# A change to a kernel

A Trainium2 kernel in Tile. Each change is traced through the code before it is run; then its result is given, and at the end why.

## The inputs

The reference program's inputs, by name, type and shape:

~~~text
L0_attn_inputs: float32 [8, 1024, 128]
L0_attn_ln_gamma: float32 [128]
L0_attn_ln_beta: float32 [128]
L0_attn_Wq: float32 [16, 16]
L0_attn_bq: float32 [16]
L0_attn_Wk: float32 [16, 16]
L0_attn_bk: float32 [16]
L0_attn_Wv: float32 [16, 16]
L0_attn_bv: float32 [16]
L0_attn_Wp: float32 [16, 16]
L0_attn_u_bias: float32 [8, 16]
L0_attn_v_bias: float32 [8, 16]
L0_attn_Wo: float32 [128, 128]
L0_attn_bo: float32 [128]
L0_ffn_Wr1: float32 [128, 64]
L0_ffn_br1: float32 [64]
L0_ffn_ln_scale: float32 [64]
L0_ffn_ln_bias: float32 [64]
L0_ffn_Wr2: float32 [64, 8]
L0_ffn_br2: float32 [8]
L0_ffn_W1: float32 [8, 128, 1024]
L0_ffn_b1: float32 [8, 1024]
L0_ffn_W2: float32 [8, 512, 128]
L0_ffn_b2: float32 [8, 128]
~~~

## The kernel

This version passes the check below. Parts that the changes do not touch are left out, as marked.

~~~python
import math
from contextlib import ExitStack
import numpy as np
import concourse.bass as bass
import concourse.bass_types as bass_types
import concourse.tile as tile
from concourse import mybir
from concourse.masks import make_identity
from concourse._compat import with_exitstack
F32 = mybir.dt.float32
BF16 = mybir.dt.bfloat16
I32 = mybir.dt.int32
AF = mybir.ActivationFunctionType
ALU = mybir.AluOpType
AX = mybir.AxisListType
PSUM = bass.MemoryType.PSUM
P = 128
NB, S, D = 8, 1024, 128
H, DH = 8, 16
HG = 4
NG = H // HG
NT = S // P
NTT = NB * NT
QB = 512
NQ = S // QB
TQ = QB // P
NE, FF = 8, 512
NFC = FF // P
DR = 64
BT = 256
HB = BT // P
NPAIR = 2 * NB * S
NBLK = NPAIR // BT + NE - 1
REG = NB * S
XW = D + 2
# ... lines 36 to 57 stand in the diff
        for d in range(DH):
            cst[DH * h + d, C_PPAD + 128 * g + 32 * j + d] = 1.0
        for f in range(DH // 2):
# ... lines 61 to 97 stand in the diff
    x_v = a["inputs"].rearrange("b (n p) e -> p (b n) e", p=P)
    out_v = out.rearrange("b (n p) e -> p (b n) e", p=P)
    keep = ctx.enter_context(tc.tile_pool(name="keep", bufs=1))
    dram = ctx.enter_context(tc.tile_pool(name="dram", bufs=1, space=bass.MemoryType.DRAM))
    xs = dram.tile([NE * REG + P, XW], F32, name="xs")
    ys = dram.tile([NPAIR + NBLK * BT, D], F32, name="ys")
    xall = keep.tile([P, NTT, D], F32, name="xall")
    for b in range(NB):
        nc.sync.dma_start(xall[:, b * NT:(b + 1) * NT, :], x_v[:, b * NT:(b + 1) * NT, :])
    ident = keep.tile([P, P], F32, name="ident")
    make_identity(nc, ident)
    ones = keep.tile([P, P], F32, name="ones")
    nc.gpsimd.memset(ones, 1.0)
    wr1_sb = keep.tile([P, DR], F32, name="wr1_sb")
    wr2_sb = keep.tile([DR, NE], F32, name="wr2_sb")
# ... lines 113 to 119 stand in the diff
    def rsqrt(pool, r, var, eps, tag):
        v = pool.tile([P, NTT], F32, name=f"rv_{tag}", tag="rs_v")
        nc.vector.tensor_scalar(v, var, float(eps), None, ALU.add)
        s = pool.tile([P, NTT], F32, name=f"rs_{tag}", tag="rs_s")
        nc.scalar.activation(s, v, AF.Sqrt)
        nc.vector.reciprocal(r, s)
        nc.vector.tensor_tensor(s, r, r, ALU.mult)
        nc.vector.tensor_tensor(s, s, v, ALU.mult)
        nc.vector.tensor_scalar(s, s, -0.5, 1.5, ALU.mult, ALU.add)
        nc.vector.tensor_tensor(r, r, s, ALU.mult)
    def moments(pool, mv, src, n):
        st = pool.tile([P, 6], F32, name=f"st_{n}", tag="bnst")
        nc.vector.bn_stats(st, src)
        nc.vector.bn_aggr(mv[:, n, :], st)
    def col(mv, k):
        return mv[:, :, k:k + 1].rearrange("p n o -> p (n o)")
    with ExitStack() as at:
        acst = at.enter_context(tc.tile_pool(name="acst", bufs=1))
# ... lines 138 to 156 stand in the diff
            m = acst.tile([P, width], BF16, name=name)
            nc.gpsimd.memset(m, 0.0)
# ... lines 159 to 174 stand in the diff
            sb = sp.tile([DH, 3], F32, name="sb")
            for i, n in enumerate(("bq", "bk", "bv")):
                nc.scalar.dma_start(sb[:, i:i + 1], a[n].rearrange("(p o) -> p o", o=1))
            rep = sp.tile([DH, P], F32, name="rep")
            nc.scalar.dma_start(rep, a["rep"])
            uv = sp.tile([P, 2], F32, name="uv")
            for i, n in enumerate(("u_bias", "v_bias")):
# ... lines 182 to 199 stand in the diff
                nc.gpsimd.dma_start(lns[:, i:i + 1], a[n].rearrange("(p o) -> p o", o=1))
            nc.gpsimd.dma_start(lt, a["lt"])
            nc.gpsimd.dma_start(rev, a["rev"])
            pr = bank("pr")
            nc.tensor.matmul(pr[:, 0:64], lhsT=rep, rhs=small.rearrange("p w d -> p (w d)"), start=True, stop=True)
            nc.tensor.matmul(pr[:, 64:67], lhsT=rep, rhs=sb, start=True, stop=True)
# ... lines 206 to 215 stand in the diff
                    rp[:, DH * i:DH * i + DH].unsqueeze(1).to_broadcast([P, n, DH]),
# ... lines 217 to 222 stand in the diff
                    blocks(t[:, :, 0:DH], i, HG * g, HG)
            wq_b = sp.tile([P, H, DH], F32, name="wq_b")
            blocks(wq_b, 0, 0, H)
            wp_b = sp.tile([P, H, DH], F32, name="wp_b")
            blocks(wp_b, 3, 0, H)
            pt = bank("pt")
            nc.tensor.transpose(pt[:, 0:P], wq_b.rearrange("p h d -> p (h d)"), ident)
            wqT = sp.tile([P, P], F32, name="wqT")
            nc.vector.tensor_copy(wqT, pt[:, 0:P])
            bcol = sp.tile([P, 2], F32, name="bcol")
            nc.vector.tensor_tensor(bcol, uv, rp[:, 64:65].to_broadcast([P, 2]), ALU.add)
# ... lines 234 to 255 stand in the diff
            r1b = sp.tile([P, NTT], F32, name="r1b")
            rsqrt(sp, r1, col(mv1, 1), 1e-5, "a")
            nc.vector.tensor_tensor(var2, r1, r1, ALU.mult)
# ... lines 259 to 458 stand in the diff
    widx = fp.tile([P, NBLK], I32, name="widx")
    xidx = fp.tile([P, NBLK, HB], I32, name="xidx")
    yoff = fp.tile([P, NBLK, HB], I32, name="yoff")
    with ExitStack() as ro:
        rk = ro.enter_context(tc.tile_pool(name="rk", bufs=1))
        r2p = ro.enter_context(tc.tile_pool(name="r2p", bufs=2))
        ps_w = ro.enter_context(tc.tile_pool(name="ps_w", bufs=2, space=PSUM))
        ps_n = ro.enter_context(tc.tile_pool(name="ps_n", bufs=2, space=PSUM))
        rows = rk.tile([P, NTT, 2, XW], F32, name="rows")
        dsts = rk.tile([P, NTT, 2], I32, name="dsts")
        nc.gpsimd.iota(dsts, pattern=[[P, NTT], [NB * S, 2]], base=0, channel_multiplier=1)
        nc.vector.tensor_copy(rows[:, :, :, D + 1:XW].bitcast(I32), dsts.unsqueeze(3))
        spare = rk.tile([P, XW], F32, name="spare")
        nc.gpsimd.memset(spare, 0.0)
        nc.sync.dma_start(xs[NE * REG:NE * REG + P, :], spare)
        ltb = rk.tile([P, P], BF16, name="ltb")
        nc.vector.tensor_copy(ltb, lt)
# ... lines 476 to 478 left out
        nc.gpsimd.iota(offs, pattern=[[REG, NE]], base=0, channel_multiplier=0, allow_small_or_imprecise_dtypes=True)
        r2 = rk.tile([P, NTT], F32, name="r2")
        rsqrt(rk, r2, col(mv2, 1), 1e-5, "c")
        hs = rk.tile([P, NTT, DR], F32, name="hs")
        mvh = rk.tile([P, NTT, 2], F32, name="mvh")
        for b in range(NB):
            sl = slice(b * NT, (b + 1) * NT)
            xn = rows[:, sl, 0, 0:D]
            nc.gpsimd.tensor_tensor(xn, xall[:, sl, :], col(mv2, 0)[:, sl].unsqueeze(2).to_broadcast([P, NT, D]), ALU.subtract)
            nc.gpsimd.tensor_tensor(xn, xn, r2[:, sl].unsqueeze(2).to_broadcast([P, NT, D]), ALU.mult)
            nc.vector.tensor_copy(rows[:, sl, 1, 0:D], xn)
            pt = ps_w.tile([P, S], F32, name=f"yt{b}", tag="w")
            for n in range(NT):
                nc.tensor.transpose(pt[:, n * P:(n + 1) * P], rows[:, b * NT + n, 0, 0:D], ident)
            xlT = r2p.tile([P, S], F32, name=f"xlT{b}", tag="xlT")
            nc.scalar.copy(xlT, pt)
# ... lines 495 to 501 stand in the diff
        rsqrt(rk, rh, col(mvh, 1), 1e-6, "d")
        lg = rk.tile([P, NTT, NE], F32, name="lg")
        for b in range(NB):
            sl = slice(b * NT, (b + 1) * NT)
            hb = hs[:, sl, :]
            nc.gpsimd.tensor_tensor(hb, hb, col(mvh, 0)[:, sl].unsqueeze(2).to_broadcast([P, NT, DR]), ALU.subtract)
            nc.gpsimd.tensor_tensor(hb, hb, rh[:, sl].unsqueeze(2).to_broadcast([P, NT, DR]), ALU.mult)
            pt = ps_w.tile([P, S], F32, name=f"ht{b}", tag="w")
            for n in range(NT):
                nc.tensor.transpose(pt[0:DR, n * P:(n + 1) * P], hs[:, b * NT + n, :], ident)
            hT = r2p.tile([DR, S], F32, name=f"hT{b}", tag="hT")
            nc.scalar.activation(hT, pt[0:DR, :], AF.Gelu_apprx_tanh, bias=lns[:, 1:2], scale=lns[:, 0:1])
# ... lines 514 to 520 stand in the diff
        ex = rk.tile([P, NTT, NE], F32, name="ex")
        tt = rk.tile([P, NTT, NE], F32, name="tt")
        ss = [rk.tile([P, NTT, NE], F32, name=f"s{k}") for k in range(2)]
        top = rk.tile([P, NTT], F32, name="top")
        ms = [rk.tile([P, NTT], F32, name=f"m{k}") for k in range(2)]
        nc.vector.tensor_reduce(top, lg, AX.X, ALU.max)
        nc.vector.tensor_tensor(lg, lg, over(top), ALU.subtract)
        nc.scalar.activation(ex, lg, AF.Exp)
        def first(sel, src, m):
            nc.vector.tensor_reduce(m, src, AX.X, ALU.max)
            nc.vector.tensor_tensor(tt, src, over(m), ALU.is_equal)
            nc.vector.tensor_tensor(tt, tt, revb, ALU.mult)
            nc.vector.tensor_reduce(top, tt, AX.X, ALU.max)
            nc.vector.tensor_tensor(sel, tt, over(top), ALU.is_equal)
        first(ss[0], ex, ms[0])
        nc.vector.scalar_tensor_tensor(lg, ss[0], -4.0, ex, ALU.mult, ALU.add)
        first(ss[1], lg, ms[1])
        sel = rk.tile([P, NTT + 1, NE], BF16, name="sel")
        nc.vector.tensor_tensor(sel[:, 0:NTT, :], ss[0], ss[1], ALU.add)
        nc.vector.memset(sel[:, NTT:NTT + 1, :], 0.0)
        nc.vector.tensor_tensor(top, ms[0], ms[1], ALU.add)
        nc.vector.reciprocal(top, top)
        for k in range(2):
            nc.vector.tensor_tensor(rows[:, :, k, D:D + 1], ms[k].unsqueeze(2), top.unsqueeze(2), ALU.mult)
        slot = rk.tile([P, NTT, 2], I32, name="slot")
        for b in range(NB):
            b0 = b * NT
            pr = ps_n.tile([P, NT + 1, NE], F32, name=f"rank{b}", tag="n")
            nc.tensor.matmul(pr[:, 0:NT, :], lhsT=ltb, rhs=sel[:, b0:b0 + NT, :], start=True, stop=False)
            nc.tensor.matmul(pr[:, NT, :], lhsT=ltb, rhs=sel[:, NTT, :], start=False, stop=False)
            for n in range(NT):
                nc.tensor.matmul(pr[:, n + 1:NT + 1, :], lhsT=onesb,
                                 rhs=sel[:, b0 + n:b0 + n + 1, :].to_broadcast([P, NT - n, NE]),
                                 start=False, stop=(n == NT - 1))
            pos = r2p.tile([P, NT + 1, NE], F32, name=f"pos{b}", tag="pos")
            nc.vector.tensor_tensor(pos, pr, offs.unsqueeze(1).to_broadcast([P, NT + 1, NE]), ALU.add)
            nc.vector.tensor_copy(offs, pos[:, NT, :])
            for k in range(2):
                at_ = r2p.tile([P, NT, NE], F32, name=f"at{b}_{k}", tag="at")
                nc.vector.tensor_tensor(at_, pos[:, 0:NT, :], ss[k][:, b0:b0 + NT, :], ALU.mult)
                af = r2p.tile([P, NT], F32, name=f"af{b}_{k}", tag="af")
                nc.vector.tensor_reduce(af, at_, AX.X, ALU.add)
# ... lines 563 to 568 left out
        def tab(pattern, name, base=0, chan=0):
            t = rk.tile([P] + [c for _, c in pattern], F32, name=name)
            nc.gpsimd.iota(t, pattern=pattern, base=base, channel_multiplier=chan, allow_small_or_imprecise_dtypes=True)
            return t
        KB = REG // BT
        steps = tab([[0, NE], [BT, KB]], "steps")
# ... lines 575 to 623 left out
    f2 = ctx.enter_context(tc.tile_pool(name="f2", bufs=2))
    f3 = ctx.enter_context(tc.tile_pool(name="f3", bufs=3))
    ps_h = ctx.enter_context(tc.tile_pool(name="ps_h", bufs=4, space=PSUM))
    ps_x = ctx.enter_context(tc.tile_pool(name="ps_x", bufs=1, space=PSUM))
    ps_y = ctx.enter_context(tc.tile_pool(name="ps_y", bufs=2, space=PSUM))
    ps_t = ctx.enter_context(tc.tile_pool(name="ps_t", bufs=1, space=PSUM))
# ... lines 630 to 636 left out
    def turn_in(i, xb):
        pt = ps_x.tile([P, BT], F32, name=f"xp{i}", tag="x")
        for k in range(HB):
            nc.tensor.transpose(pt[:, k * P:(k + 1) * P], xb[:, k, 0:D], ident)
        xt = f2.tile([P, BT], F32, name=f"xt{i}", tag="xt")
# ... lines 642 to 645 left out
    def hidden(i, wb, xt):
        gt = f2.tile([P, NFC, BT], F32, name=f"gt{i}", tag="gt")
        for c in range(NFC):
            ph = ps_h.tile([P, 2, BT], F32, name=f"h{i}_{c}", tag="h")
# ... lines 650 to 660 left out
        nc.scalar.activation(yb, y, AF.Identity, bias=wb[:, B2_0:B2_0 + 1])
        return i, xb, yb
    def send(i, xb, yb):
        pt = ps_t.tile([P, HB, D], F32, name=f"yp{i}", tag="t")
# ... lines 665 to 668 left out
        to = f3.tile([P, HB], I32, name=f"to{i}", tag="to")
# ... lines 670 to 674 left out
    got = {i: fetch(i) for i in range(2)}
    xts = {0: turn_in(0, got[0][1])}
# ... lines 677 to 689 left out
    for b in range(NB):
        sl = slice(b * NT, (b + 1) * NT)
        yk = []
        for k in range(2):
            t = fin.tile([P, NT, D], F32, name=f"yk{b}_{k}", tag=f"yk{k}")
            r0 = k * NB * S + b * S
# ... lines 696 to 708 left out
    return np.concatenate(parts, axis=2).reshape(NE * P, WW)
_ATTN = ["inputs", "ln_gamma", "ln_beta", "Wq", "bq", "Wk", "bk", "Wv", "bv", "Wp", "u_bias", "v_bias", "Wo", "bo"]
_FFN = ["Wr1", "br1", "ln_scale", "ln_bias", "Wr2", "br2", "W1", "b1", "W2", "b2"]
def kernel(**inputs):
# ... lines 713 to 717 left out
    arrays, aps = {}, {}
    for n, v in given.items():
        v = np.ascontiguousarray(v)
        arrays[f"in_{n}"] = v
        aps[n] = nc.dram_tensor(f"in_{n}", v.shape, mybir.dt.from_np(v.dtype), kind="ExternalInput").ap()
# ... lines 723 to 727 left out
~~~

## The check

Each version is built for the chip and then run in the instruction-level simulator with its race detector on. The run must end, and the outputs must be finite and agree with the reference within bounds. A version can fail by a data race, a semaphore race, a deadlock, NaN or inf, wrong values, a read of memory that it has not written, or a refusal by the build. The simulator fills memory that was never written with NaN and refuses most reads of bytes that still belong to an earlier tile. Tile gives a tile its slot at its first write; tiles of one tag take their slots in the order in which the code first writes them, while other ready work may be reordered; a deadlock over slots is found when the kernel is built.

## Change 1, to the kernel above

~~~diff
--- before.py
+++ after.py
@@ -36,22 +36,23 @@
 WW = 2 * FF + NFC * D + 2 * NFC + 1
 SCALE = 1.0 / math.sqrt(D)
 BIG = -1.0e30
+SBUFS = 15
 C_PPAD, C_RPAD = 0, 256
-C_SEL4, C_SELD, C_BM, C_ONE = 1280, 1284, 1288, 1296
-C_END = 1297
+C_BM, C_ONE, C_BLK, C_SUM = 768, 776, 777, 905
+C_END = 1033
 def _constants():
     div = np.exp(np.arange(0, D, 2, dtype=np.float32) * np.float32(-math.log(10000.0) / D))
     w = div.astype(np.float64)
     cst = np.zeros((P, C_END))
-    tab_c = np.ones((P, NG, S + 1))
-    tab_s = np.zeros((P, NG, S + 1))
-    tab_p = np.zeros((P, NG, S))
-    pos = np.arange(S + 1, dtype=np.float64)
+    tab = np.zeros((NG, P, 3, S))
+    tab_u = np.zeros((NG, P, S))
+    tab[:, :, 0] = 1.0
+    pos = np.arange(S, dtype=np.float64)
     for j in range(HG):
         r = 32 * j
-        cst[r:r + DH, C_SEL4 + j] = 1.0
-        cst[r + DH, C_SELD + j] = 1.0
         cst[r + DH:r + 32, C_ONE] = 1.0
+        cst[r:r + DH, C_BLK + r:C_BLK + r + 32] = 1.0
+        cst[r + DH, C_SUM + r:C_SUM + r + 32] = 1.0
     for h in range(H):
         g, j = divmod(h, HG)
         cst[DH * h:DH * h + DH, C_BM + h] = 1.0
@@ -61,37 +62,43 @@
             wf = w[DH // 2 * h + f]
             a, b = DH * h + 2 * f, DH * h + 2 * f + 1
             ra, rb = 32 * j + DH + 2 * f, 32 * j + DH + 2 * f + 1
-            for kind, delta in ((0, S - 1), (2, -1)):
-                base = C_RPAD + 512 * g + 128 * kind
-                c, s = math.cos(delta * wf), math.sin(delta * wf)
-                cst[a, base + ra], cst[b, base + ra] = c, -s
-                cst[a, base + rb], cst[b, base + rb] = s, c
-                base += 128
-                cst[a, base + rb], cst[b, base + rb] = c, -s
-                cst[a, base + ra], cst[b, base + ra] = s, c
-            tab_c[ra, g] = tab_c[rb, g] = np.cos(pos * wf)
-            tab_s[ra, g] = np.sin(pos * wf)
-            tab_s[rb, g] = -np.sin(pos * wf)
-            tab_p[ra, g] = np.sin(pos[:S] * wf)
-            tab_p[rb, g] = np.cos(pos[:S] * wf)
-    tab_c *= SCALE
-    tab_s *= SCALE
+            base = C_RPAD + 256 * g
+            cst[a, base + ra] = cst[b, base + rb] = 1.0
+            cst[a, base + P + rb] = cst[b, base + P + ra] = 1.0
+            tab[g, [ra, rb], 0] = np.cos(pos * wf)
+            tab[g, ra, 1] = np.sin(pos * wf)
+            tab[g, rb, 1] = -np.sin(pos * wf)
+            tab[g, ra, 2] = np.sin((pos + S - 1) * wf)
+            tab[g, rb, 2] = np.cos((pos + S - 1) * wf)
+            tab_u[g, ra] = np.sin((pos - 1) * wf)
+            tab_u[g, rb] = np.cos((pos - 1) * wf)
+    tab[:, :, 0:2] *= SCALE
     rep = np.zeros((DH, P))
     for h in range(H):
         rep[np.arange(DH), DH * h + np.arange(DH)] = 1.0
     rev = np.tile(NE - np.arange(NE), (P, 1))
-    out = {"cst": cst, "tab_c": tab_c, "tab_s": tab_s, "tab_p": tab_p, "lt": np.triu(np.ones((P, P)), 1), "rep": rep, "rev": rev}
+    out = {"cst": cst, "tab": tab, "tab_u": tab_u, "lt": np.triu(np.ones((P, P)), 1), "rep": rep, "rev": rev}
     return {k: np.ascontiguousarray(v, dtype=np.float32) for k, v in out.items()}
-def _interleave(*gens):
-    live = list(gens)
-    while live:
-        for item in list(live):
-            for _ in range(item[1]):
-                try:
-                    next(item[0])
-                except StopIteration:
-                    live.remove(item)
-                    break
+def _units(qc):
+    d0 = qc * TQ
+    out = []
+    for kt in range(NT):
+        if kt >= d0 + TQ:
+            out.append(([(1, kt, 0, QB)], [(QB - 1, QB, 1, 0)] if kt == d0 + TQ else []))
+        elif kt < d0:
+            out.append(([(0, kt, 0, QB)], []))
+    for i in range(TQ + 1):
+        c = i * P
+        pieces, masks = [], []
+        if i > 0:
+            pieces.append((1, d0 + i - 1, 0, c))
+            lo = max(c - P - 1, 0)
+            masks.append((lo, c, 1, lo - (c - P - 1)))
+        if i < TQ:
+            pieces.append((0, d0 + i, c, QB))
+            masks.append((c, c + P, 0, 0))
+        out.append((pieces, masks))
+    return out
 @with_exitstack
 def kernel_body(ctx: ExitStack, tc: tile.TileContext, a: dict, out: bass.AP):
     nc = tc.nc
@@ -113,7 +120,7 @@
     lns = keep.tile([DR, 2], F32, name="lns")
     lt = keep.tile([P, P], F32, name="lt")
     rev = keep.tile([P, NE], F32, name="rev")
-    rows_bc = keep.tile([P, DH + DR + NE], F32, name="rows_bc")
+    rows_bc = keep.tile([P, DR + NE], F32, name="rows_bc")
     mv1 = keep.tile([P, NTT, 2], F32, name="mv1")
     mv2 = keep.tile([P, NTT, 2], F32, name="mv2")
     r1 = keep.tile([P, NTT], F32, name="r1")
@@ -138,19 +145,14 @@
         ps_sc = at.enter_context(tc.tile_pool(name="ps_sc", bufs=2, space=PSUM))
         ps_ms = at.enter_context(tc.tile_pool(name="ps_ms", bufs=3, space=PSUM))
         ps_av = at.enter_context(tc.tile_pool(name="ps_av", bufs=1, space=PSUM))
-        def wide(name):
-            return ps_sc.tile([P, 2, QB], F32, name=name, tag="sc")
         def bank(name):
             return ps_ms.tile([P, QB], F32, name=name, tag="ms")
-        cst = acst.tile([P, C_END], F32, name="cst")
-        nc.scalar.dma_start(cst, a["cst"])
-        tabc = acst.tile([P, NG, S + 1], F32, name="tabc")
-        tabs = acst.tile([P, NG, S + 1], F32, name="tabs")
-        tabp = acst.tile([P, NG, S], F32, name="tabp")
         gb = acst.tile([P, 2], F32, name="gb")
-        sel4 = cst[:, C_SEL4:C_SEL4 + HG]
-        seld = cst[:, C_SELD:C_SELD + HG]
-        onecol = cst[:, C_ONE:C_ONE + 1]
+        blk = acst.tile([P, P], F32, name="blk")
+        nc.scalar.dma_start(blk, a["cst"][:, C_BLK:C_BLK + P])
+        sums = acst.tile([P, P], F32, name="sums")
+        nc.scalar.dma_start(sums, a["cst"][:, C_SUM:C_SUM + P])
+        kus = [acst.tile([P, S], F32, name=f"ku{g}") for g in range(NG)]
         identb = acst.tile([P, P], BF16, name="identb")
         make_identity(nc, identb)
         def mask(name, width, base, chan, step):
@@ -159,16 +161,16 @@
             nc.gpsimd.affine_select(out=m, in_=m, compare_op=ALU.is_ge, fill=BIG, base=base,
                                     pattern=[[step, width]], channel_multiplier=chan)
             return m
-        mu = mask("mu", P + 1, -2, -1, 1)
-        ml = mask("ml", P, 0, 1, -1)
-        wq_p = [acst.tile([P, HG, 32], F32, name=f"wq_p{g}") for g in range(NG)]
+        mu = mask("mu", P + 1, -1, 1, -1)
+        ml = mask("ml", P, 0, -1, 1)
         wk_p = [acst.tile([P, HG, 32], F32, name=f"wk_p{g}") for g in range(NG)]
         wv_p = [acst.tile([P, HG, 32], F32, name=f"wv_p{g}") for g in range(NG)]
         wo_p = [acst.tile([P, D], F32, name=f"wo_p{g}") for g in range(NG)]
-        wc = [acst.tile([P, 4, P], F32, name=f"wc{g}") for g in range(NG)]
-        bias = [acst.tile([P, 6], F32, name=f"bias{g}") for g in range(NG)]
-        bv_bc = acst.tile([P, HG, 32], F32, name="bv_bc")
+        wc = [acst.tile([P, 2, P], F32, name=f"wc{g}") for g in range(NG)]
+        bias = [acst.tile([P, 4], F32, name=f"bias{g}") for g in range(NG)]
         with tc.tile_pool(name="setup", bufs=1) as sp:
+            cst = sp.tile([P, C_BLK], F32, name="cst")
+            nc.scalar.dma_start(cst, a["cst"][:, 0:C_BLK])
             small = sp.tile([DH, 4, DH], F32, name="small")
             for i, n in enumerate(("Wq", "Wk", "Wv", "Wp")):
                 nc.scalar.dma_start(small[:, i, :], a[n])
@@ -182,18 +184,16 @@
                 nc.scalar.dma_start(uv[:, i:i + 1], a[n].rearrange("h (d o) -> (h d) o", o=1))
             for i, n in enumerate(("ln_gamma", "ln_beta")):
                 nc.scalar.dma_start(gb[:, i:i + 1], a[n].rearrange("(p o) -> p o", o=1))
-            row = sp.tile([1, DH + DR + NE], F32, name="row")
-            nc.scalar.dma_start(row[:, 0:DH], a["bv"].rearrange("(o p) -> o p", o=1))
-            nc.scalar.dma_start(row[:, DH:DH + DR], a["br1"].rearrange("(o p) -> o p", o=1))
-            nc.scalar.dma_start(row[:, DH + DR:], a["br2"].rearrange("(o p) -> o p", o=1))
+            row = sp.tile([1, DR + NE], F32, name="row")
+            nc.scalar.dma_start(row[:, 0:DR], a["br1"].rearrange("(o p) -> o p", o=1))
+            nc.scalar.dma_start(row[:, DR:], a["br2"].rearrange("(o p) -> o p", o=1))
             for g in range(NG):
                 nc.vector.memset(wo_p[g], 0.0)
                 for j in range(HG):
                     h = HG * g + j
                     nc.scalar.dma_start(wo_p[g][32 * j:32 * j + DH, :], a["Wo"][DH * h:DH * h + DH, :])
+                nc.scalar.dma_start(kus[g], a["tab_u"][g])
             nc.scalar.dma_start(wo_p[0][DH:DH + 1, :], a["bo"].rearrange("(o p) -> o p", o=1))
-            for t, n in ((tabc, "tab_c"), (tabs, "tab_s"), (tabp, "tab_p")):
-                nc.scalar.dma_start(t, a[n])
             nc.gpsimd.dma_start(wr1_sb, a["Wr1"])
             nc.gpsimd.dma_start(wr2_sb, a["Wr2"])
             for i, n in enumerate(("ln_scale", "ln_bias")):
@@ -206,10 +206,8 @@
             rp = sp.tile([P, 67], F32, name="rp")
             nc.vector.tensor_copy(rp, pr[:, 0:67])
             pb = bank("pb")
-            nc.tensor.matmul(pb[:, 0:DH + DR + NE], lhsT=ones[0:1, :], rhs=row, start=True, stop=True)
-            nc.vector.tensor_copy(rows_bc, pb[:, 0:DH + DR + NE])
-            nc.vector.memset(bv_bc, 1.0)
-            nc.vector.tensor_copy(bv_bc[:, :, 0:DH], rows_bc[:, 0:DH].unsqueeze(1).to_broadcast([P, HG, DH]))
+            nc.tensor.matmul(pb[:, 0:DR + NE], lhsT=ones[0:1, :], rhs=row, start=True, stop=True)
+            nc.vector.tensor_copy(rows_bc, pb[:, 0:DR + NE])
             def blocks(dst, i, h0, n):
                 nc.vector.tensor_tensor(
                     dst,
@@ -217,6 +215,7 @@
                     cst[:, C_BM + h0:C_BM + h0 + n].unsqueeze(2).to_broadcast([P, n, DH]),
                     ALU.mult,
                 )
+            wq_p = [sp.tile([P, HG, 32], F32, name=f"wq_p{g}") for g in range(NG)]
             for g in range(NG):
                 for i, t in ((0, wq_p[g]), (1, wk_p[g]), (2, wv_p[g])):
                     nc.vector.memset(t, 0.0)
@@ -234,22 +233,22 @@
             for g in range(NG):
                 ppad = cst[:, C_PPAD + P * g:C_PPAD + P * g + P]
                 pg = bank(f"pg{g}")
-                nc.tensor.matmul(pg, lhsT=wp_b.rearrange("p h d -> p (h d)"),
-                                 rhs=cst[:, C_RPAD + 512 * g:C_RPAD + 512 * g + 512], start=True, stop=True)
-                gm = sp.tile([P, 4, P], F32, name=f"gm{g}")
-                nc.vector.tensor_copy(gm.rearrange("p k c -> p (k c)"), pg)
+                nc.tensor.matmul(pg[:, 0:2 * P], lhsT=wp_b.rearrange("p h d -> p (h d)"),
+                                 rhs=cst[:, C_RPAD + 256 * g:C_RPAD + 256 * g + 256], start=True, stop=True)
+                gm = sp.tile([P, 2, P], F32, name=f"gm{g}")
+                nc.vector.tensor_copy(gm.rearrange("p k c -> p (k c)"), pg[:, 0:2 * P])
                 pm = bank(f"pm{g}")
-                nc.tensor.matmul(pm, lhsT=wqT, rhs=gm.rearrange("p k c -> p (k c)"), start=True, stop=True)
-                nc.vector.tensor_copy(wc[g].rearrange("p k c -> p (k c)"), pm)
+                nc.tensor.matmul(pm[:, 0:2 * P], lhsT=wqT, rhs=gm.rearrange("p k c -> p (k c)"), start=True, stop=True)
+                nc.vector.tensor_copy(wc[g].rearrange("p k c -> p (k c)"), pm[:, 0:2 * P])
                 nc.vector.tensor_tensor(wc[g][:, 0, :], wc[g][:, 0, :], wq_p[g].rearrange("p j c -> p (j c)"), ALU.add)
                 pc = bank(f"pc{g}")
-                for k in range(4):
-                    nc.tensor.matmul(pc[:, k:k + 1], lhsT=gm[:, k, :], rhs=bcol[:, 1:2], start=True, stop=(k % 2 == 1))
-                    if k % 2 == 0:
+                for k in range(2):
+                    nc.tensor.matmul(pc[:, k:k + 1], lhsT=gm[:, k, :], rhs=bcol[:, 1:2], start=True, stop=(k == 1))
+                    if k == 0:
                         nc.tensor.matmul(pc[:, k:k + 1], lhsT=ppad, rhs=bcol[:, 0:1], start=False, stop=True)
-                nc.tensor.matmul(pc[:, 4:6], lhsT=ppad, rhs=rp[:, 65:67], start=True, stop=True)
-                nc.vector.tensor_copy(bias[g], pc[:, 0:6])
-                nc.vector.tensor_tensor(bias[g][:, 5:6], bias[g][:, 5:6], onecol, ALU.add)
+                nc.tensor.matmul(pc[:, 2:4], lhsT=ppad, rhs=rp[:, 65:67], start=True, stop=True)
+                nc.vector.tensor_copy(bias[g], pc[:, 0:4])
+                nc.vector.tensor_tensor(bias[g][:, 3:4], bias[g][:, 3:4], cst[:, C_ONE:C_ONE + 1], ALU.add)
             for n in range(NTT):
                 moments(sp, mv1, xall[:, n, :], n)
             var2 = sp.tile([P, NTT], F32, name="var2")
@@ -259,200 +258,232 @@
             nc.vector.tensor_tensor(var2, var2, col(mv1, 1), ALU.mult)
             rsqrt(sp, r1b, var2, 1e-5, "b")
             nc.vector.tensor_tensor(r1, r1, r1b, ALU.mult)
-        zero = acst.tile([P, 8 * XW], F32, name="zero")
+        zero = acst.tile([P, 4 * XW], F32, name="zero")
         nc.vector.memset(zero, 0.0)
-        nc.sync.dma_start(ys[NPAIR:NPAIR + P, :], zero[:, 0:D])
-        for r0 in range(0, NE * REG, 8 * P):
-            nc.sync.dma_start(xs[r0:r0 + 8 * P, :].rearrange("(p r) x -> p (r x)", p=P), zero)
+        nc.gpsimd.dma_start(ys[NPAIR:NPAIR + P, :], zero[:, 0:D])
+        for r0 in range(0, NE * REG, 4 * P):
+            nc.gpsimd.dma_start(xs[r0:r0 + 4 * P, :].rearrange("(p r) x -> p (r x)", p=P), zero)
         ap1 = at.enter_context(tc.tile_pool(name="ap1", bufs=1))
         ap2 = at.enter_context(tc.tile_pool(name="ap2", bufs=2))
-        ap3 = at.enter_context(tc.tile_pool(name="ap3", bufs=3))
-        def normed(pool, b, mean, r, name):
-            sl = slice(b * NT, (b + 1) * NT)
-            t = pool.tile([P, NT, D], F32, name=name, tag="xn")
-            nc.gpsimd.tensor_tensor(t, xall[:, sl, :], mean[:, sl].unsqueeze(2).to_broadcast([P, NT, D]), ALU.subtract)
-            nc.gpsimd.tensor_tensor(t, t, r[:, sl].unsqueeze(2).to_broadcast([P, NT, D]), ALU.mult)
-            return t
-        def prepare(b):
-            xn = normed(ap1, b, col(mv1, 0), r1, f"xn{b}")
-            pt = wide(f"xt{b}")
-            flat = pt.rearrange("p c q -> p (c q)")
-            for n in range(NT):
-                nc.tensor.transpose(flat[:, n * P:(n + 1) * P], xn[:, n, :], ident)
-            xt = ap2.tile([P, S + 1], F32, name=f"xT{b}", tag="xT")
-            nc.scalar.activation(xt[:, 0:S], flat, AF.Identity, bias=gb[:, 1:2], scale=gb[:, 0:1])
-            nc.gpsimd.memset(xt[:, S:S + 1], 0.0)
-            return xt
+        aps = at.enter_context(tc.tile_pool(name="aps", bufs=SBUFS))
+        pairs = [(b, g, qc, pr) for b in range(NB) for g in range(NG) for qc in range(NQ) for pr in range(HG // 2)]
+        units = [_units(qc) for qc in range(NQ)]
+        NU = len(units[0])
         def flat(t):
             return t.rearrange("p j c -> p (j c)")
-        def spread(src, name):
-            nb = ap1.tile([P, QB], F32, name=f"nb_{name}", tag="nb")
-            nc.vector.tensor_copy(nb.rearrange("p (n x) -> p n x", x=32), src.unsqueeze(2).to_broadcast([P, TQ * HG, 32]))
-            ps = bank(name)
-            for n in range(TQ):
-                nc.tensor.transpose(ps[:, n * P:(n + 1) * P], nb[:, n * P:(n + 1) * P], ident)
-            return ps
-        def project(b, g, xt, s):
+        def prepare(b):
+            sl = slice(b * NT, (b + 1) * NT)
+            xn = ap1.tile([P, NT, D], F32, name=f"xn{b}", tag="xn")
+            nc.gpsimd.tensor_tensor(xn, xall[:, sl, :], col(mv1, 0)[:, sl].unsqueeze(2).to_broadcast([P, NT, D]), ALU.subtract)
+            nc.gpsimd.tensor_tensor(xn, xn, r1[:, sl].unsqueeze(2).to_broadcast([P, NT, D]), ALU.mult)
+            xt = ap2.tile([P, S], F32, name=f"xT{b}", tag="xT")
+            for hf in range(NQ):
+                pt = bank(f"xt{b}_{hf}")
+                for n in range(TQ):
+                    nc.tensor.transpose(pt[:, n * P:(n + 1) * P], xn[:, hf * TQ + n, :], ident)
+                nc.scalar.activation(xt[:, hf * QB:(hf + 1) * QB], pt, AF.Identity, bias=gb[:, 1:2], scale=gb[:, 0:1])
+            return xt
+        def heads(t, lo, c0, c1):
+            return [t[32 * j + lo:32 * j + lo + DH, c0:c1] for j in range(HG)]
+        def project(b, g, s):
             u = f"{b}_{g}"
-            ql = ap2.tile([P, S], F32, name=f"ql{u}", tag="ql")
-            qu = ap2.tile([P, S], F32, name=f"qu{u}", tag="qu")
-            ka = ap2.tile([P, S], F32, name=f"ka{u}", tag="ka")
+            if g == 0:
+                xts[b] = prepare(b)
+                yield
+            xt = xts[b]
+            z = ap2.tile([P, S + 1], F32, name=f"z{u}", tag="z")
+            zu = ap2.tile([P, S], F32, name=f"zu{u}", tag="zu")
+            kl = ap2.tile([P, S + 1], F32, name=f"kl{u}", tag="kl")
             vt = ap2.tile([P, S + 1], F32, name=f"vt{u}", tag="vt")
             va = ap2.tile([P, NT, P], F32, name=f"va{u}", tag="va")
-            bd = ap2.tile([P, NT, HG], F32, name=f"bd{u}", tag="bd")
-            s.update(ql=ql, qu=qu, ka=ka, vt=vt, va=va, bd=bd)
-            bs = bias[g]
+            ku, bs = kus[g], bias[g]
+            s.update(zs=(z, zu), ks=(kl, ku), vt=vt, va=va)
+            for t in (z, kl, vt):
+                nc.vector.memset(t[:, S:S + 1], 0.0)
             for hf in range(NQ):
-                c0 = hf * QB
-                for up, dst in ((0, ql), (1, qu)):
-                    k, o = 2 * up, c0 + up
-                    pq = wide(f"pq{u}_{hf}_{up}")
-                    if up:
-                        nc.tensor.matmul(pq[:, 0, :], lhsT=flat(wq_p[g]), rhs=xt[:, c0:c0 + QB], start=True, stop=False)
-                    nc.tensor.matmul(pq[:, 0, :], lhsT=wc[g][:, k, :], rhs=xt[:, o:o + QB], start=not up, stop=True)
-                    nc.tensor.matmul(pq[:, 1, :], lhsT=wc[g][:, k + 1, :], rhs=xt[:, o:o + QB], start=True, stop=True)
-                    t1 = ap1.tile([P, QB], F32, name=f"t1{u}_{hf}_{up}", tag="t1")
-                    t2 = ap1.tile([P, QB], F32, name=f"t2{u}_{hf}_{up}", tag="t2")
-                    nc.vector.scalar_tensor_tensor(t1, pq[:, 0, :], bs[:, k:k + 1], tabc[:, g, o:o + QB], ALU.add, ALU.mult)
-                    nc.vector.scalar_tensor_tensor(t2, pq[:, 1, :], bs[:, k + 1:k + 2], tabs[:, g, o:o + QB], ALU.add, ALU.mult)
-                    nc.gpsimd.tensor_tensor(dst[:, c0:c0 + QB], t1, t2, ALU.add)
-                    yield
-                pk = wide(f"pk{u}_{hf}")
-                nc.tensor.matmul(pk[:, 0, :], lhsT=flat(wk_p[g]), rhs=xt[:, c0:c0 + QB], start=True, stop=True)
-                nc.tensor.matmul(pk[:, 1, :], lhsT=flat(wv_p[g]), rhs=xt[:, c0:c0 + QB], start=True, stop=True)
-                nc.vector.scalar_tensor_tensor(ka[:, c0:c0 + QB], pk[:, 0, :], bs[:, 4:5], tabp[:, g, c0:c0 + QB], ALU.add, ALU.add)
-                nc.scalar.activation(vt[:, c0:c0 + QB], pk[:, 1, :], AF.Identity, bias=bs[:, 5:6])
+                c = slice(hf * QB, hf * QB + QB)
+                tb = ap2.tile([P, 3, QB], F32, name=f"tb{u}_{hf}", tag="tb")
+                nc.sync.dma_start(tb, a["tab"][g][:, :, c])
+                ts = []
+                for k in range(2):
+                    pq = bank(f"pq{u}_{hf}_{k}")
+                    nc.tensor.matmul(pq, lhsT=wc[g][:, k, :], rhs=xt[:, c], start=True, stop=True)
+                    t = ap1.tile([P, QB], F32, name=f"t{k}{u}_{hf}", tag=f"t{k}")
+                    nc.vector.scalar_tensor_tensor(t, pq, bs[:, k:k + 1], tb[:, k, :], ALU.add, ALU.mult)
+                    ts.append(t)
+                nc.gpsimd.tensor_tensor(z[:, c], ts[0], ts[1], ALU.add)
                 yield
-            nc.gpsimd.memset(vt[:, S:S + 1], 0.0)
-            pd = ap1.tile([P, S], F32, name=f"pd{u}", tag="pd")
-            nc.gpsimd.tensor_tensor(pd[:, 0:S - 1], ql[:, 0:S - 1], ka[:, 1:S], ALU.mult)
-            nc.gpsimd.memset(pd[:, S - 1:S], BIG)
-            pv = wide(f"pv{u}").rearrange("p c (n x) -> p (c n) x", x=P)
-            for n in range(NT):
-                nc.tensor.matmul(pv[:, n, :], lhsT=xt[:, n * P:(n + 1) * P], rhs=flat(wv_p[g]), start=True, stop=True)
-            nc.vector.tensor_tensor(va, pv, flat(bv_bc).unsqueeze(1).to_broadcast([P, NT, P]), ALU.add)
+                pk = bank(f"pk{u}_{hf}")
+                nc.tensor.matmul(pk, lhsT=flat(wk_p[g]), rhs=xt[:, c], start=True, stop=True)
+                nc.vector.scalar_tensor_tensor(kl[:, c], pk, bs[:, 2:3], tb[:, 2, :], ALU.add, ALU.add)
+                yield
+                pv = bank(f"pv{u}_{hf}")
+                nc.tensor.matmul(pv, lhsT=flat(wv_p[g]), rhs=xt[:, c], start=True, stop=True)
+                nc.scalar.activation(vt[:, c], pv, AF.Identity, bias=bs[:, 3:4])
+                yield
+            for j in range(HG):
+                r, e = 32 * j, 32 * j + DH
+                nc.sync.dma_start(ku[r:e, :], kl[r:e, 0:S])
+                nc.sync.dma_start(zu[r:e, :], z[r:e, 0:S])
+                nc.sync.dma_start(zu[e:r + 32, :], z[e:r + 32, 1:S + 1])
+            for hf in range(NQ):
+                pt = bank(f"vt{u}_{hf}")
+                for n in range(TQ):
+                    k = hf * QB + n * P
+                    nc.tensor.transpose(pt[:, n * P:(n + 1) * P], vt[:, k:k + P], ident)
+                nc.scalar.copy(flat(va[:, hf * TQ:(hf + 1) * TQ, :]), pt)
+                yield
+        def band(u, s, qc):
+            q0 = qc * QB
+            pd = ap1.tile([P, QB], F32, name=f"pd{u}", tag="pd")
+            nc.gpsimd.tensor_tensor(pd, s["zs"][0][:, q0:q0 + QB], s["ks"][0][:, q0 + 1:q0 + QB + 1], ALU.mult)
+            if qc == NQ - 1:
+                nc.gpsimd.memset(pd[:, QB - 1:QB], BIG)
+            pb = bank(f"pb{u}")
+            nc.tensor.matmul(pb, lhsT=blk, rhs=pd, start=True, stop=True)
+            bs = ap2.tile([P, QB], F32, name=f"bs{u}", tag="bs")
+            nc.scalar.copy(bs, pb)
+            pt = bank(f"pbt{u}").rearrange("p (t c) -> p t c", c=P)
+            for t in range(TQ):
+                nc.tensor.transpose(pt[:, t, :], bs[:, t * P:(t + 1) * P], ident)
+            bd = ap2.tile([P, TQ, HG], F32, name=f"bd{u}", tag="bd")
+            nc.vector.tensor_copy(bd, pt.rearrange("p t (j x) -> p t j x", x=32)[:, :, :, 0])
+            mall = ap2.tile([P, TQ, HG], F32, name=f"ma{u}", tag="ma")
+            return dict(bs=bs, bd=bd, mall=mall)
+        def score(pi, k):
+            b, g, qc, pr = pairs[pi]
+            s, js = state[b, g], (2 * pr, 2 * pr + 1)
+            u = f"{pi}_{k}"
+            pieces, masks = units[qc][k]
+            ps = ps_sc.tile([P, 2, QB], F32, name=f"sc{u}", tag="sc")
+            n = len(pieces) + len(masks)
+            at_ = 0
+            for up, kt, c0, c1 in pieces:
+                for x, j in enumerate(js):
+                    r = slice(32 * j, 32 * j + 32)
+                    nc.tensor.matmul(ps[:, x, c0:c1], lhsT=s["ks"][up][r, kt * P:(kt + 1) * P],
+                                     rhs=s["zs"][up][r, qc * QB + c0:qc * QB + c1], start=(at_ == 0), stop=(at_ == n - 1))
+                at_ += 1
+            for c0, c1, up, m0 in masks:
+                for x in range(2):
+                    nc.tensor.matmul(ps[:, x, c0:c1], lhsT=identb, rhs=(ml, mu)[up][:, m0:m0 + c1 - c0],
+                                     start=False, stop=(at_ == n - 1))
+                at_ += 1
+            sx = aps.tile([P, 2, QB], F32, name=f"sx{u}", tag="sx")
+            nc.scalar.copy(sx, ps)
+            sxs[pi, k] = sx
+            if k == 1:
+                rs[pi] = ap2.tile([P, 2, QB], F32, name=f"r{pi}", tag="r")
+            if k > 0:
+                nc.vector.tensor_tensor(rs[pi], ps, sxs[pi, 0] if k == 1 else rs[pi], ALU.max)
+        def maxima(pi):
+            b, g, qc, pr = pairs[pi]
+            bn, r = bands[pi // 2], rs.pop(pi)
+            mq = ap2.tile([P, 2, TQ], F32, name=f"mq{pi}", tag="mq")
+            for x in range(2):
+                pt = bank(f"rt{pi}_{x}")
+                for t in range(TQ):
+                    nc.tensor.transpose(pt[:, t * P:(t + 1) * P], r[:, x, t * P:(t + 1) * P], ident)
+                nc.vector.tensor_reduce(mq[:, x, :], pt.rearrange("p (t c) -> p t c", c=P), AX.X, ALU.max)
+            sl = slice(2 * pr, 2 * pr + 2)
+            nc.vector.tensor_tensor(bn["mall"][:, :, sl].rearrange("p t j -> p j t"), mq,
+                                    bn["bd"][:, :, sl].rearrange("p t j -> p j t"), ALU.max)
+        def spread(pi):
+            pr = pairs[pi][3]
+            mall = bands[pi // 2]["mall"]
+            mr = ap2.tile([P, 2, QB], F32, name=f"mr{pi}", tag="mr")
+            for x in range(2):
+                pt = bank(f"mt{pi}_{x}")
+                j = 2 * pr + x
+                for t in range(TQ):
+                    nc.tensor.transpose(pt[:, t * P:(t + 1) * P], mall[:, t, j:j + 1].to_broadcast([P, P]), ident)
+                nc.vector.tensor_copy(mr[:, x, :], pt)
+            mrs[pi] = mr
+        def power(pi, k):
+            sx = sxs[pi, k]
+            eng = nc.vector if k in (2, 6) else nc.gpsimd
+            eng.tensor_tensor(sx, sx, mrs[pi], ALU.subtract)
+            nc.scalar.activation(sx, sx, AF.Exp)
+        def weigh(pi, k):
+            b, g, qc, pr = pairs[pi]
+            va, sx = state[b, g]["va"], sxs.pop((pi, k))
+            if (pr, k) == (0, 0):
+                avs[pi // 2] = ps_av.tile([P, QB], F32, name=f"av{pi}", tag="av")
+            av = avs[pi // 2]
+            for up, kt, c0, c1 in units[qc][k][0]:
+                for x in range(2):
+                    j = 2 * pr + x
+                    nc.tensor.matmul(av[32 * j:32 * j + 32, c0:c1], lhsT=va[:, kt, 32 * j:32 * j + 32], rhs=sx[:, x, c0:c1],
+                                     start=(k == 0), stop=(k == NU - 1))
+        def close(ci):
+            b, g, qc, _ = pairs[2 * ci]
+            s, bn = state[b, g], bands.pop(ci)
+            q0 = qc * QB
+            pm = bank(f"pm{ci}")
+            for t in range(TQ):
+                nc.tensor.transpose(pm[:, t * P:(t + 1) * P], bn["mall"][:, t, :].unsqueeze(2).to_broadcast([P, HG, 32]), ident)
+            eb = ap1.tile([P, QB], F32, name=f"eb{ci}", tag="eb")
+            nc.vector.tensor_tensor(eb, bn["bs"], pm, ALU.subtract)
+            nc.scalar.activation(eb, eb, AF.Exp)
+            nc.gpsimd.tensor_tensor(eb, eb, s["vt"][:, q0 + 1:q0 + 1 + QB], ALU.mult)
             yield
-            pb_ = bank(f"pb{u}")
-            for n in range(NT):
-                nc.tensor.matmul(pb_[:, n * HG:(n + 1) * HG], lhsT=pd[:, n * P:(n + 1) * P], rhs=sel4, start=True, stop=True)
-            nc.vector.tensor_copy(flat(bd), pb_[:, 0:NT * HG])
+            cx = ap1.tile([P, QB], F32, name=f"cx{ci}", tag="cx")
+            nc.vector.tensor_tensor(cx, avs.pop(ci), eb, ALU.add)
+            pn = bank(f"pn{ci}")
+            nc.tensor.matmul(pn, lhsT=sums, rhs=cx, start=True, stop=True)
+            nc.vector.tensor_tensor(cx, cx, pn, ALU.divide)
             yield
-        def attend(b, g, s):
-            u = f"{b}_{g}"
-            ql, qu, ka, vt, va, bd = (s[k] for k in ("ql", "qu", "ka", "vt", "va", "bd"))
-            neg = ap2.tile([P, NT, HG], F32, name=f"neg{u}", tag="neg")
-            avs = {}
-            def score(qt, j):
-                r, qc = slice(32 * j, 32 * j + 32), slice(qt * P, qt * P + P)
-                dg = bank(f"dg{u}_{qt}_{j}")[:, 0:P]
-                t = wide(f"sc{u}_{qt}_{j}")
-                above = []
-                for c in range(NQ):
-                    k0 = c * QB
-                    cut = min(max(qt * P - k0, 0), QB)
-                    lo, hi = max(qt * P - k0, 0), min(qt * P + P + 1 - k0, QB)
-                    if cut > 0:
-                        nc.tensor.matmul(t[:, c, 0:cut], lhsT=ql[r, qc], rhs=ka[r, k0:k0 + cut],
-                                         start=True, stop=(cut == QB))
-                    if cut < QB:
-                        nc.tensor.matmul(t[:, c, cut:QB], lhsT=qu[r, qc], rhs=ka[r, k0 + cut:k0 + QB],
-                                         start=(cut == 0), stop=(hi <= lo))
-                    if hi > lo:
-                        above.append((c, lo, hi, k0 + lo - qt * P))
-                nc.tensor.matmul(dg, lhsT=ql[r, qc], rhs=ka[r, qc], start=True, stop=False)
-                nc.tensor.matmul(dg, lhsT=identb, rhs=ml, start=False, stop=True)
-                for c, lo, hi, m0 in above:
-                    nc.tensor.matmul(t[:, c, lo:hi], lhsT=identb, rhs=mu[:, m0:m0 + hi - lo], start=False, stop=True)
-                tf = t.rearrange("p c k -> p (c k)")
-                mx = ap3.tile([P, 3], F32, name=f"mx{u}_{qt}_{j}", tag="mx")
-                nc.vector.tensor_reduce(mx[:, 0:1], dg, AX.X, ALU.max)
-                nc.vector.tensor_reduce(mx[:, 1:2], tf, AX.X, ALU.max)
-                nc.vector.tensor_copy(mx[:, 2:3], bd[:, qt, j:j + 1])
-                nm = neg[:, qt, j:j + 1]
-                nc.vector.tensor_reduce(nm, mx, AX.X, ALU.max, negate=True)
-                et = ap3.tile([P, S], F32, name=f"et{u}_{qt}_{j}", tag="et")
-                ed = ap3.tile([P, P], F32, name=f"ed{u}_{qt}_{j}", tag="ed")
-                nc.scalar.activation(ed, dg, AF.Exp, bias=nm)
-                nc.scalar.activation(et, tf, AF.Exp, bias=nm)
-                nc.gpsimd.tensor_tensor(et[:, qc], et[:, qc], ed, ALU.add)
-                return qt, j, et
-            def turn(qt, j, et):
-                eT = ap3.tile([P, NT, P], F32, name=f"eT{u}_{qt}_{j}", tag="eT")
-                for c in range(NQ):
-                    ps = bank(f"tp{u}_{qt}_{j}_{c}")
-                    for n in range(TQ):
-                        k = c * QB + n * P
-                        nc.tensor.transpose(ps[:, n * P:(n + 1) * P], et[:, k:k + P], ident)
-                    dst = eT[:, c * TQ:(c + 1) * TQ, :].rearrange("p n q -> p (n q)")
-                    if c == 0:
-                        nc.scalar.copy(dst, ps)
-                    else:
-                        nc.vector.tensor_copy(dst, ps)
-                return qt, j, eT
-            def weigh(qt, j, eT):
-                q, n = divmod(qt, TQ)
-                if (n, j) == (0, 0):
-                    avs[q] = ps_av.tile([P, QB], F32, name=f"av{u}_{q}", tag="av")
-                o = avs[q][32 * j:32 * j + 32, n * P:(n + 1) * P]
-                for kt in range(NT):
-                    nc.tensor.matmul(o, lhsT=va[:, kt, 32 * j:32 * j + 32], rhs=eT[:, kt, :],
-                                     start=(kt == 0), stop=(kt == NT - 1))
-                return q if (n, j) == (TQ - 1, HG - 1) else None
-            def close(q):
-                q0, t0 = q * QB, q * TQ
-                eb = ap2.tile([P, TQ * HG], F32, name=f"eb{u}_{q}", tag="eb")
-                nc.vector.tensor_tensor(eb, flat(bd[:, t0:t0 + TQ, :]), flat(neg[:, t0:t0 + TQ, :]), ALU.add)
-                nc.scalar.activation(eb, eb, AF.Exp)
-                ctxt = ap2.tile([P, QB], F32, name=f"cx{u}_{q}", tag="cx")
-                nc.vector.tensor_tensor(ctxt, spread(eb, f"sb{u}_{q}"), vt[:, q0 + 1:q0 + 1 + QB], ALU.mult)
-                nc.vector.tensor_tensor(ctxt, avs[q], ctxt, ALU.add)
-                yield
-                pn = bank(f"pn{u}_{q}")
-                for n in range(TQ):
-                    nc.tensor.matmul(pn[:, n * HG:(n + 1) * HG], lhsT=ctxt[:, n * P:(n + 1) * P], rhs=seld, start=True, stop=True)
-                rd = ap2.tile([P, TQ * HG], F32, name=f"rd{u}_{q}", tag="rd")
-                nc.vector.reciprocal(rd, pn[:, 0:TQ * HG])
-                yield
-                nc.vector.tensor_tensor(ctxt, ctxt, spread(rd, f"sr{u}_{q}"), ALU.mult)
-                yield
-                po = bank(f"po{u}_{q}").rearrange("p (n e) -> p n e", e=D)
-                for n in range(TQ):
-                    nc.tensor.matmul(po[:, n, :], lhsT=ctxt[:, n * P:(n + 1) * P], rhs=wo_p[g], start=True, stop=True)
-                t0 = b * NT + q * TQ
-                nc.vector.tensor_tensor(xall[:, t0:t0 + TQ, :], po, xall[:, t0:t0 + TQ, :], ALU.add)
-                if g == NG - 1:
-                    for n in range(t0, t0 + TQ):
-                        moments(ap3, mv2, xall[:, n, :], n)
-                yield
-            scored, turned, closing = [], [], []
-            steps = [(qt, j) for qt in range(NT) for j in range(HG)]
-            for i in range(len(steps) + 3):
-                if i < len(steps):
-                    scored.append(score(*steps[i]))
-                if i >= 3:
-                    q = weigh(*turned.pop(0))
-                    if q is not None:
-                        closing.append(close(q))
-                if 2 <= i < len(steps) + 2:
-                    turned.append(turn(*scored.pop(0)))
-                if closing and next(closing[0], 0) == 0:
-                    closing.pop(0)
-                yield
-            for c in closing:
-                for _ in c:
-                    yield
-        units = [(b, g) for b in range(NB) for g in range(NG)]
-        xts = {0: prepare(0)}
-        state = {n: {} for n in units}
-        _interleave((project(0, 0, xts[0], state[0, 0]), 1))
-        for i, (b, g) in enumerate(units):
-            work = [(attend(b, g, state[b, g]), 4)]
-            if i + 1 < len(units):
-                nb_, ng = units[i + 1]
-                if nb_ not in xts:
-                    xts[nb_] = prepare(nb_)
-                work.append((project(nb_, ng, xts[nb_], state[nb_, ng]), 1))
-            _interleave(*work)
+            po = bank(f"po{ci}").rearrange("p (n e) -> p n e", e=D)
+            for n in range(TQ):
+                nc.tensor.matmul(po[:, n, :], lhsT=cx[:, n * P:(n + 1) * P], rhs=wo_p[g], start=True, stop=True)
+            t0 = b * NT + qc * TQ
+            nc.vector.tensor_tensor(xall[:, t0:t0 + TQ, :], po, xall[:, t0:t0 + TQ, :], ALU.add)
+            if g == NG - 1:
+                for n in range(t0, t0 + TQ):
+                    moments(ap2, mv2, xall[:, n, :], n)
+            yield
+        xts, state, bands, sxs, rs, mrs, avs = {}, {}, {}, {}, {}, {}, {}
+        order = [(b, g) for b in range(NB) for g in range(NG)]
+        state[order[0]] = {}
+        for _ in project(*order[0], state[order[0]]):
+            pass
+        LAG_P, LAG_W = NU + 3, NU + 5
+        total = len(pairs) * NU
+        per = NU * NQ * (HG // 2)
+        closing, coming = [], None
+        for t in range(total + LAG_W + 4):
+            if t < total:
+                pi, k = divmod(t, NU)
+                b, g, qc, pr = pairs[pi]
+                if t % per == 0:
+                    n = t // per + 1
+                    coming = None
+                    if n < len(order):
+                        state[order[n]] = {}
+                        coming = project(*order[n], state[order[n]])
+                if (pr, k) == (0, 2):
+                    bands[pi // 2] = band(f"{b}_{g}_{qc}", state[b, g], qc)
+                score(pi, k)
+                if coming is not None and t % 3 == 2:
+                    next(coming, 0)
+            if NU <= t < total + NU + 1:
+                pi, k = divmod(t - NU, NU)
+                if k == 0 and pi < len(pairs):
+                    maxima(pi)
+                if k == 1:
+                    spread(pi)
+            if LAG_P <= t < total + LAG_P:
+                power(*divmod(t - LAG_P, NU))
+            if LAG_W <= t < total + LAG_W:
+                pi, k = divmod(t - LAG_W, NU)
+                weigh(pi, k)
+                if (pairs[pi][3], k) == (HG // 2 - 1, NU - 1):
+                    closing.append(close(pi // 2))
+            if closing and next(closing[0], 0) == 0:
+                closing.pop(0)
+        for c in closing:
+            for _ in c:
+                pass
     fp = ctx.enter_context(tc.tile_pool(name="fp", bufs=1))
     xs_v = bass_types.dram_disjoint_views(xs, 2 * NTT)
     ys_v = bass_types.dram_disjoint_views(ys, NBLK * HB)
@@ -495,7 +526,7 @@
             ph = ps_n.tile([P, NT, DR], F32, name=f"ph{b}", tag="n")
             for n in range(NT):
                 nc.tensor.matmul(ph[:, n, :], lhsT=xlT[:, n * P:(n + 1) * P], rhs=wr1_sb, start=True, stop=True)
-            nc.vector.tensor_tensor(hs[:, sl, :], ph, rows_bc[:, DH:DH + DR].unsqueeze(1).to_broadcast([P, NT, DR]), ALU.add)
+            nc.vector.tensor_tensor(hs[:, sl, :], ph, rows_bc[:, 0:DR].unsqueeze(1).to_broadcast([P, NT, DR]), ALU.add)
             for n in range(b * NT, (b + 1) * NT):
                 moments(r2p, mvh, hs[:, n, :], n)
         rh = rk.tile([P, NTT], F32, name="rh")
@@ -514,7 +545,7 @@
             pl = ps_n.tile([P, NT, NE], F32, name=f"pl{b}", tag="n")
             for n in range(NT):
                 nc.tensor.matmul(pl[:, n, :], lhsT=hT[:, n * P:(n + 1) * P], rhs=wr2_sb, start=True, stop=True)
-            nc.vector.tensor_tensor(lg[:, sl, :], pl, rows_bc[:, DH + DR:].unsqueeze(1).to_broadcast([P, NT, NE]), ALU.add)
+            nc.vector.tensor_tensor(lg[:, sl, :], pl, rows_bc[:, DR:].unsqueeze(1).to_broadcast([P, NT, NE]), ALU.add)
         def over(t):
             return t.unsqueeze(2).to_broadcast([P, NTT, NE])
         revb = rev.unsqueeze(1).to_broadcast([P, NTT, NE])
~~~

### Trace

1. Hunks in order.
- Constants: SBUFS=15; new column map ending at 1033; tables `tab` [2,128,3,1024] and `tab_u` [2,128,1024]. `_units` replaces `_interleave`.
- keep: `rows_bc` shrinks to 72 columns.
- acst: `blk`, `sums`, `kus` added; the old tables go; masks rebuilt; `wq_p` and `cst` move to `setup`; `wc` has 2 blocks, `bias` 4 columns.
- `bv_bc` and the bv row are gone; matmuls into pg and pm are narrower, and those into pc are fewer.
- Zero fill: [P, 520], issued from gpsimd.
- Attention: scores are now [key, query]; tags z, zu, kl, vt, va, tb, bs, bd, ma, r, mq, mr, sx; PSUM tags sc, ms, av.
- Router: `rows_bc` offsets move to 0 and DR.

2. Columns. C_RPAD is 256 + 256g, ending at 768; C_BM is 768..775, C_ONE 776, C_BLK 777..904, C_SUM 905..1032. The setup `cst` loads 0:777, which includes C_ONE. All later uses of `cst` lie within `setup`, and so do those of `wq_p`.

3. Is the rotation still right? For a pair (a, b), z_ra = a cos p + b sin p and z_rb = b cos p − a sin p. Against sin/cos(k+S−1), this gives a sin(k−p+S−1) + b cos(k−p+S−1), as the old delta S−1 gave. The upper part uses `zu[e:r+32]` = z at p+1 and a table at k−1, giving k−p−2, which is the old delta −1 with the shifted column. Content rows of `zu` are unshifted and `ku` content is copied from `kl`. The four heads' DMAs cover all 128 rows of `zu`; `ku` rows 16..31 of each block come from `tab_u`. Every byte is written before a score reads it.

4. Units by hand. qc=0: kt 4..7 give four units, plus i=0..4, so NU=9. qc=1: kt 0..3 plus five, again 9. Unit k=0 is full width in both. i=1: pieces (1,d0,0,128) and (0,d0+1,128,512); masks (0,128,1,1) and (128,256,0,0). i=4: one piece 0..512, mask 383..512, m0=0, width 129, which `mu` has. kt=4 in qc=0 masks column 511 with m0=0.

5. Mask sense. `mu` keeps −1+p−f ≥ 0 with f = q−(tile start)+1, so k ≥ q+2. `ml` keeps f−p ≥ 0, so k ≤ q. The gap k=q+1 is `band`, whose `blk` sums content rows only, as `sel4` did. Its last column holds 16·BIG, finite, and exp makes it 0; `vt` and `kl` column S are memset. Values agree.

6. PSUM bits in `score`. x=0 and x=1 are separate banks. The first piece starts and clears its bank; the second piece writes other columns with clear bits and overwrites; masks then add. In each bank all pieces use the same row group 32j; the full-height mask matmul follows as before the change. In `weigh`, `start=(k == 0)` is full width and touches only quadrant j. The Trainium skill's PSUM page makes the clear per bank and quadrant, so pair 1 leaves the sums of heads 0 and 1 intact.

7. PSUM space: sc 2×2 banks, ms 3, av 1: 8 exactly.

8. Does SBUF fit? Bytes per partition, padded to 32.
- keep: 32768 + 3·512 (ident, ones, lt) + 256 + 3·32 + 288 + 2·512 + 256 = 36224.
- acst: 32 + 1024 + 8192 + 256 + 288 + 256 + 3072 + 2048 + 64 + 2080 = 17312.
- ap1: 4096 + 5·2048 = 14336.
- ap2: xT 4096, z/kl/vt 3·4128, zu 4096, va 4096, tb 6144, bs 2048, bd+ma 128, r 4096, mq 32, mr 4096, bnst 32 = 41248; twice is 82496.
- aps: 15·4096 = 61440.
Total 211808, against 208 KiB = 212992. It fits by about 1,200 bytes; the Trainium skill's SBUF page gives that limit only as approximate.

9. sx slots. sx of step t is written by `score` at t and last read by `weigh` at t+14. sx of t−15 is weighed at t−1, before `score(t)`. Fifteen slots suffice exactly.

10. Can the single av slot deadlock? The last `weigh` of a chunk is at T; close part 1 runs at T. At T+1 `weigh` of the next chunk opens a new av before close part 2 reads the old one (`avs.pop(ci)`). That read needs eb, old av and the free cx slot, nothing the blocked matmul makes. It can be scheduled past the blocked write, so no cycle forms.

11. vt slots. Project m+1 memsets vt at t=36m+2, while the last close of m−1 reads vt(m−1) at 36m+13. The memset waits. The first pv bank (third call, t=8) is then held, since its evacuation writes vt. Do the other two ms banks let close through? Until `pm` at t=13, pq, pk, maxima and spread banks are evacuated into tiles already free, so one bank suffices and close proceeds. The second pv comes at t=17. With g=0 each call comes one later, no worse.

12. Other lifetimes. 36 steps give 12 calls; project needs 8, or 9 with `prepare`. `ku[g]` is rewritten in the following group's turn, after all its scores. r: written 9pi+1..8, read at 9pi+9, two slots. bs/ma: band(ci+2) at 18ci+38, close(ci) at 18ci+31. mr: spread at 9pi+10, power from 9pi+12. All generated in order, with Tile adding the waits.

13. Drain. `maxima` is guarded by `pi < len(pairs)`; `power` and `weigh` stop at total; leftover closes run after. No key error.

14. Operand legality. `maxima`, `close` and `score` give VectorE one PSUM input each. GpSimd's compute sees only SBUF, with z, pd, eb and sx among its tiles. `ALU.divide` of cx by pn has one PSUM operand, and each pn row is a positive sum. Stepless broadcasts serve as transpose inputs, one of them 3-D (`[P, HG, 32]`) against a 2-D output; the sizes match at 128, but whether the builder insists on equal rank is not visible.

15. Normalisation. `sums` spreads row r+16, the ones row, over 32 rows; after division row 16 is 1 and `wo_p[0]` row 16 adds bo. `va` from transposed `vt` carries the same ones through bias column 3.

16. Zero fill: 512 rows per DMA as 4·130 floats, 128 DMAs over 65536 rows, covering it. Ordering against the scatters rests on Tile's tracking of xs; the scatter lines are left out.

17. Weighing. No value fault, race or slot cycle follows from the printed lines. The riskiest points are the SBUF total, closed by the 211808 sum, and the early opening of av, closed by the independence of the `avs.pop(ci)` read. The leftover doubt is a build refusal over the 3-D transpose input or divide. The forecast is a pass.

Verdict before the run: it passes the check (chance of passing: 77 in 100).

### Result

The version was refused by the build.

~~~text
AssertionError: matmul: the stationary operand (lhsT) lowers to [[16, 128], [1, 4], [0, 32]], which must be a [K, M] pattern with exactly one free dimension (got 3 dims including the partition dim); slice or rearrange lhsT so its free dims merge (the compiler back end: "RHS AP can only have one free dimension")
  line 756, in kernel: kernel_body(tc, aps, out)
  line 482, in kernel_body: if closing and next(closing[0], 0) == 0:
  line 424, in close: nc.tensor.transpose(pm[:, t * P:(t + 1) * P], bn["mall"][:, t, :].unsqueeze(2).to_broadcast([P, HG, 32]), ident)
~~~

## Trying a fix

Step 14 left this open. `[1, 4], [0, 32]` are HG heads repeated 32 times for `lhsT` in `close`; the steps cannot merge. `spread` repeats one column, so it is legal. The repeat must be materialised; `eb`, not yet live, holds it without new SBUF.

~~~diff
--- before.py
+++ after.py
@@ -420,8 +420,10 @@
             s, bn = state[b, g], bands.pop(ci)
             q0 = qc * QB
+            eb = ap1.tile([P, QB], F32, name=f"eb{ci}", tag="eb")
+            nc.vector.tensor_copy(eb.rearrange("p (n x) -> p n x", x=32),
+                                  flat(bn["mall"]).unsqueeze(2).to_broadcast([P, TQ * HG, 32]))
             pm = bank(f"pm{ci}")
             for t in range(TQ):
-                nc.tensor.transpose(pm[:, t * P:(t + 1) * P], bn["mall"][:, t, :].unsqueeze(2).to_broadcast([P, HG, 32]), ident)
-            eb = ap1.tile([P, QB], F32, name=f"eb{ci}", tag="eb")
+                nc.tensor.transpose(pm[:, t * P:(t + 1) * P], eb[:, t * P:(t + 1) * P], ident)
             nc.vector.tensor_tensor(eb, bn["bs"], pm, ALU.subtract)
             nc.scalar.activation(eb, eb, AF.Exp)
~~~

Each transpose now reads 128 adjacent columns, one free dimension, and row 32j+x of `pm` still receives head j. The subtraction overwrites `eb` only after reading all of `pm`, hence after the transposes. No tile is added, so the space total stands. The slot of `eb` is claimed one operation earlier, after the previous chunk's sum, which adds no cycle. What remains is a later refusal that this one hid, such as the divide, or a slot deadlock. Chance of passing: 77 in 100.

The patched version was refused by the build.

~~~text
DOES NOT COMPILE: (TensorTensor: I-1234)Source Kernel "kernel:"File "kernel.py",line 436 [INTERNAL_ERROR] [NCC_IXCG966] Instruction engine check failed (DVE)
 6# 0x00005565DAD5459B in bin/walrus_driver
[cut]
~~~

### A second try, on top of the first

The first fault is gone, and one it hid now shows. The build passes the transposes in `close`, and code generation refuses the `TensorTensor` at line 436 with "Instruction engine check failed (DVE)"; the message is cut after its stack frames. The transpose stood at line 424 and the patch added two lines above the rest, so 436 is `nc.vector.tensor_tensor(cx, cx, pn, ALU.divide)`. The add at 433 also takes one PSUM and one SBUF input, and additions of that form stood in the passing kernel, so the likely culprit is the operation. Change 1 brought it in place of `reciprocal` and a multiply. A repair needs the quotient without it: `eb` is dead after the add and can hold the reciprocal. No other printed line uses `ALU.divide`.

~~~diff
--- before.py
+++ after.py
@@ -434,5 +434,6 @@
             pn = bank(f"pn{ci}")
             nc.tensor.matmul(pn, lhsT=sums, rhs=cx, start=True, stop=True)
-            nc.vector.tensor_tensor(cx, cx, pn, ALU.divide)
+            nc.vector.reciprocal(eb, pn)
+            nc.vector.tensor_tensor(cx, cx, eb, ALU.mult)
             yield
             po = bank(f"po{ci}").rearrange("p (n e) -> p n e", e=D)
~~~

The passing kernel already took `reciprocal` from a PSUM tile into SBUF, and the multiply reads SBUF only. Every row of `pn` is a positive sum, so nothing becomes infinite. `eb` is held slightly longer but is released before the next chunk's `close` claims it, and no bytes are added. Code generation came after Tile's scheduling, so slots and space likely hold. The simulated run has not been seen; a race or wrong value there is the remaining risk. Chance of passing: 85 in 100.

The patched version passed the check.

The run passed in the simulator, not on a chip. It confirms that the two patches together cure both refusals; neither was shown passing alone. The reciprocal and multiply may round differently from one divide. In the first try, the subtraction comes after the transposes because it reads `pm`, which they write; it need not have read all of `pm` before it begins to overwrite `eb`. "The repeat must be materialised" is too strong: single-column repeats, as in `spread`, are accepted, so transposing per head is an untried alternative. The first patch adds a vector copy per chunk, the second a vector operation.

## Why change 1 failed

The free dims would merge only if the head step were 32 times the inner step; that product is zero. The one-free-dim rule comes from the build's message. Before the change, `spread` copied its repeats into `nb` first.

The second refusal comes from code generation, and its message names only an engine check on a `TensorTensor` at line 436. That VectorE's `tensor_tensor` does not take `ALU.divide` here follows from what stands on that line and from the pass once the divide is replaced. Operand placement is not the fault, since `nc.vector.tensor_tensor(eb, bn["bs"], pm, ALU.subtract)` also takes its second input from PSUM and stands in the patched version. Before the change, `nc.vector.reciprocal(rd, pn[:, 0:TQ * HG])` and a multiply did this work.

On a chip. The build refuses this version, so no program exists and nothing reaches a chip.

The trace in hindsight. The forecast was wrong. Step 14 reached the operand but tested the wrong property: "one of them 3-D (`[P, HG, 32]`) against a 2-D output; the sizes match at 128". It asked about equal rank between input and output, called that not visible, and never wrote down the strides. Step 17 kept "a build refusal over the 3-D transpose input or divide" only as leftover doubt beside a pass.

The printed code hinted at the limit: the 3-D weights go in as `wq_b.rearrange("p h d -> p (h d)")` and `flat(wk_p[g])`.

The divide doubt was real too, but the first refusal hid it. Step 14 counted its PSUM operands and did not ask whether the engine takes the operation. Recounting step 8 gives 211808 bytes again, and the patched version adds no tile. Its pass agrees with the slot arguments of steps 9 to 12.

To carry over. When a change feeds a broadcast or sliced view into a transpose or as `lhsT`, write out its [step, count] pairs and check that all free dims merge into one; a zero-step repeat inside a stepped dim does not merge and can first be copied out or split into single-column repeats. When a change brings in an ALU operation that the passing kernel never gave to that instruction, treat it as a separate build risk and prefer a form already in use.
